# Two modulated layers: recurrent mixing, windowed attention, and routed expert networks

A Trainium2 kernel in raw Bass, and a series of changes to it. Each change is traced through the code, then its result is given.

The kernel runs eight batch items, one per trip of a `Fori` loop that each of the five engines executes on its own queue. The sync engine loads `x` and stores it back, the tensor engine multiplies and transposes into eight PSUM banks, the Vector and Scalar engines evacuate those banks, and GpSimd does normalisation scales and products in SBUF. A prologue prepares the modulation gates on the Vector engine and counts them in `mod_done`. Many buffers are views of shared tensors such as `rows`, `region` and `hh`, so they are reused within one trip. All ordering between engines comes from explicit semaphores, whose wait values inside the loop are computed from the trip index `b` and the position inside the trip.

## The inputs

The reference program's inputs, by name, type and shape:

~~~text
L0_attn_x: float32 [8, 512, 128]
L0_attn_ddlerp_w: float32 [128, 128]
L0_attn_mix_r: float32 [128]
L0_attn_mix_k: float32 [128]
L0_attn_mix_v: float32 [128]
L0_attn_mix_g: float32 [128]
L0_attn_mix_w: float32 [128]
L0_attn_r_w: float32 [128, 128]
L0_attn_k_w: float32 [128, 128]
L0_attn_v_w: float32 [128, 128]
L0_attn_g_w: float32 [128, 128]
L0_attn_w_w: float32 [128, 128]
L0_attn_out_w: float32 [128, 128]
L0_attn_gn_weight: float32 [128]
L0_attn_gn_bias: float32 [128]
L0_ffn_ln_scale: float32 [128]
L0_ffn_ln_bias: float32 [128]
L0_ffn_gate_w: float32 [8, 128]
L0_ffn_Wg: float32 [8, 128, 256]
L0_ffn_Wu: float32 [8, 128, 256]
L0_ffn_Wd: float32 [8, 256, 128]
L0_ffn_sWg: float32 [128, 256]
L0_ffn_sWu: float32 [128, 256]
L0_ffn_sWd: float32 [256, 128]
L0_c: float32 [8, 128]
L0_wmod: float32 [128, 768]
L1_attn_pos_emb: float32 [1024, 128]
L1_attn_global_memory: float32 [1, 64, 128]
L1_attn_conv_w: float32 [128, 128, 4]
L1_attn_conv_b: float32 [128]
L1_attn_gate_w: float32 [256, 128]
L1_attn_gate_b: float32 [128]
L1_attn_out_w: float32 [128, 128]
L1_attn_out_b: float32 [128]
L1_ffn_Wgate: float32 [128, 8]
L1_ffn_bgate: float32 [8]
L1_ffn_W1: float32 [8, 128, 256]
L1_ffn_b1: float32 [8, 256]
L1_ffn_W2: float32 [8, 128, 256]
L1_ffn_b2: float32 [8, 256]
L1_ffn_Wg: float32 [8, 256, 256]
L1_ffn_bg: float32 [8, 256]
L1_ffn_Wl: float32 [8, 256, 256]
L1_ffn_bl: float32 [8, 256]
L1_ffn_W3: float32 [8, 256, 128]
L1_ffn_b3: float32 [8, 128]
L1_c: float32 [8, 128]
L1_wmod: float32 [128, 768]
~~~

## The kernel

This version passes the check below. Parts that the changes do not touch are left out, as marked.

~~~python
from contextlib import ExitStack
import concourse.bass as bass
from concourse import mybir
F32 = mybir.dt.float32
I32 = mybir.dt.int32
U32 = mybir.dt.uint32
ALU = mybir.AluOpType
ACT = mybir.ActivationFunctionType
AX = mybir.AxisListType.X
P = 128
NB, T = 8, 512
NT = T // P
H, DH = 16, 8
E, F = 8, 256
FC = F // P
WIN = 64
G = 64
HG = 4
NHG = H // HG
LN_EPS, GN_EPS, ROUTE_EPS = 1e-5, 0.00064, 1e-5
DECAY = 0.5 * 0.6065306597126334
RSQRT_MAGIC = 0x5F3759DF
(V_MIXR, V_MIXK, V_MIXV, V_MIXG, V_MIXW, V_GNW, V_GNB, V_LNS, V_LNB, V_CONVB, V_GATEB, V_B1) = range(12)
V_B2, V_BG, V_BL = V_B1 + E * FC, V_B1 + 2 * E * FC, V_B1 + 3 * E * FC
NV = V_B1 + 4 * E * FC
C_ID, C_CEN, C_AVG, C_HEAD, C_IOTA = 0, P, 2 * P, 3 * P, 3 * P + H
NC = C_IOTA + E
W_DD, W_R, W_K, W_V, W_G, W_W, W_O = range(7)
M_GA, M_GB, M_SB, M_CB = range(4)
def build(nc, io):
    nc.disable_value_cache = True
    with ExitStack() as ctx:
        def sb(name, shape, dt=F32):
            return ctx.enter_context(nc.sbuf_tensor(name, shape, dt))
        def sem(name):
            return ctx.enter_context(nc.semaphore(name))
        bank = [ctx.enter_context(nc.psum_tensor(f"bank{i}", [P, 512], F32)) for i in range(8)]
# ... lines 38 to 43 left out
        wrep = sb("wrep", [P, 2, DH, P])
        cT = sb("cT", [P, 2, NB])
        siluc = sb("siluc", [P, 2, NB])
        modT = sb("modT", [P, 2, 4, NB])
        modbc0 = sb("modbc0", [P, 4, NB, P])
        modbc1 = sb("modbc1", [P, 2, NB, P])
        modbc = (modbc0, modbc1)
        gnv = sb("gnv", [P, 3])
# ... lines 52 to 77 left out
        rows = sb("rows", [P, 12, T])
        dT, tT, eT, aT_, bT_, xr, xv, kS, dec, gs, tg, y1 = (rows[:, i, :] for i in range(12))
        gm = rows[:, 5:9, :].rearrange("p a (c k) -> p (a c) k", k=2 * G)
        eT2 = rows[:, 9:11, :].rearrange("p a (c k) -> p a c k", c=HG)
        region = sb("region", [P, H, T])
        xm = region
        silubc = region[:, 8:12, :].rearrange("p a (c k) -> p (a c) k", k=P).rearrange("p (l b) k -> p l b k", l=2)
        wmod = region[:, 12:15, :].rearrange("p a t -> p (a t)").rearrange("p (l n) -> p l n", l=2)
        lnb_bc = region[:, 15, 0:P]
        kv, st, rS, pr = (region[:, 2 * i:2 * i + 2, :] for i in range(4))
        s_sb = region[:, 0:3, :]
        a_sb = region[:, 4:8, :].rearrange("p (a c) t -> p a c t", a=2)
        o_sb = region[:, 8:12, :].rearrange("p (a c) t -> p a c t", a=2)
        gnr = sb("gnr", [P, 3, NT * H])
        owg = sb("owg", [P, P])
        obg = sb("obg", [1, P])
        lg = sb("lg", [P, NT, E])
        srt, ex = sb("srt", [P, NT, E]), sb("ex", [P, NT, E])
        idx = sb("idx", [P, NT, E], U32)
        idxf = sb("idxf", [P, NT, E])
        rsm = sb("rsm", [P, 6, NT])
        oh = sb("oh", [P, 2, NT, E])
        wf = sb("wf", [P, NT, E])
        wfT = rows[0:E, 0, :]
        vaug = sb("vaug", [P, NT, H, DH + 1])
        gaug = sb("gaug", [P, H, DH + 1])
        eG = hh[:, :, :].rearrange("p a (h k) -> p a h k", h=HG)
        eL = sb("eL", [P, 2, HG, P])
        eS = (eG, eL)
        mx = sb("mx", [P, 2, HG])
        pvn = y1[:, 0:2 * P].rearrange("p (s h c) -> p s h c", s=2, h=H)
        rec = sb("rec", [P, 2, H])
        lgT = rows[:, 3:5, :]
        names = ("settled load_w load_x stored silu_c silu_bc mod_mm mod_ev mod_done prep_p prep_v small_mm small_ev "
                 "a_st1 a_rs1 a_xh1 a_tr a_hT a_d a_dd a_t1 a_t2 a_e a_A a_B a_xr a_xv a_k a_kS a_z a_tz a_dec a_g "
                 "a_tg a_gs a_vrep a_rrep a_kv a_scan a_rS a_pr a_acc a_sq a_gn a_on a_onT a_y1 a_owg a_y a_proj a_x "
                 "a_st2 a_rs2 a_xh2 a_h2 a_st3 a_rs3 a_h2p a_h2T a_lg r0 r0d r0x "
                 "b_uv b_su b_a b_y b_acc b_x "
                 "c_st1 c_rs1 c_xh1 c_tr c_hT c_xT c_conv c_comp c_gaug_t c_gaug c_gm c_xm c_va_t c_va "
                 "c_S c_mx c_sub c_exp c_tr2 c_ev c_pv c_rec c_nrm c_ntr c_nev c_gate c_tm c_dl c_mix c_oT c_owg "
                 "c_proj c_x c_st2 c_rs2 c_xh2 c_h2p c_h2T c_lg r1 r1d r1x r1t r1w "
                 "d_p d_ac d_pr d_y d_acc d_x").split()
        S = {n: sem(n) for n in names}
        R_STEPS = (21, 20)
        block = ctx.enter_context(nc.Block())
        def bc(ap, n, axis):
            ap = ap.unsqueeze(axis)
            shape = list(ap.shape)
            shape[axis] = n
            return ap.to_broadcast(shape)
        PAIRS = [("up", 0, c) for c in range(FC)]
        for e in range(E):
            if e + 1 < E:
                PAIRS += [("up", e + 1, c) for c in range(FC)]
            PAIRS += [("gl", e, c) for c in range(FC)]
        loads = [(consts[:, :], io["consts"]), (vecs[:, :], io["vecs"]), (cT[:, :, :], io["cT"]),
                 (wmod[:, :, :], io["wmod"]), (wa0[:, :, :], io["wa0"]), (gate0[:, :], io["gate0"]),
                 (gatec[:, 1, :], io["gate1"]), (rbias[:, 1, :], io["bgate"].partition_broadcast(P)),
                 (w0u[:, :, :], io["w0u"]), (w0v[:, :, :], io["w0v"]), (w0d[:, :, :, :], io["w0d"]),
                 (posT[:, :], io["posT"]), (convw[:, :, :], io["convw"]), (gtT[:, G:2 * G], io["gmT"]),
                 (gwT[:, :, :], io["gwT"]), (wo1[:, :], io["wo1"]), (outb[:, :], io["outb"]),
                 (w1a[:, :, :], io["w1a"]), (w1b[:, :, :], io["w1b"]), (w1g[:, :, :, :], io["w1g"]),
                 (w1l[:, :, :, :], io["w1l"]), (w1d[:, :, :, :], io["w1d"]), (b3[:, :], io["b3"])]
        xin = io["x"].rearrange("b (t p) d -> b p t d", p=P)
        xout = io["out"].rearrange("b (t p) d -> b p t d", p=P)
        SCALE = float(DH) ** -0.5
        STEP_OF, total_steps = {}, 0
        for u in range(NT * 2 * NHG):
            total_steps += 1 if (u // NHG) % 2 == 0 else 2
            STEP_OF[u] = total_steps
        def settled(eng):
            eng.sem_inc(S["settled"], 1)
        @block.sync
        def _(sp):
            for dst, src in loads:
                sp.dma_start(dst, src).then_inc(S["load_w"], 16)
            with sp.Fori(0, NB) as b:
                sp.wait_ge(S["stored"], b * 16)
                sp.dma_start(x[:, :, :], xin[bass.ds(b, 1), :, :, :].squeeze(0)).then_inc(S["load_x"], 16)
                sp.wait_ge(S["d_x"], b * 2 + 2)
                sp.dma_start(xout[bass.ds(b, 1), :, :, :].squeeze(0), x[:, :, :]).then_inc(S["stored"], 16)
            sp.wait_ge(S["stored"], NB * 16)
        X = x[:, :, :]
        Xf = X.rearrange("p t d -> p (t d)")
        @block.vector
        def _(v):
            V = nc.vector
            def ln_stats(src, s, b):
                for t in range(NT):
                    V.bn_stats(stats[:, t, :], src[:, t, :]).then_inc(S[s], 1)
                v.wait_ge(S[s], b * 8 + 4)
                settled(v)
                for t in range(NT):
                    V.bn_aggr(mv[:, t, :], stats[:, t, :]).then_inc(S[s], 1)
                v.wait_ge(S[s], b * 8 + 8)
            def router(layer, b, eps):
                s = S[f"r{layer}"]
                n = [0]
                def link(ins, wait=True):
                    n[0] += 1
                    ins.then_inc(s, 1)
                    if wait:
                        v.wait_ge(s, b * R_STEPS[layer] + n[0])
                ps = bank[2][:, 0:NT * E].rearrange("p (t e) -> p t e", e=E)
                v.wait_ge(S["a_lg" if layer == 0 else "c_lg"], b + 1)
                if layer == 0:
                    v.wait_ge(S["a_rs3"], 2 * b + 2)
                    link(V.tensor_tensor(lg[:, :, :], ps, bc(rstd[:, :], E, 2), ALU.mult))
                    link(V.tensor_tensor(lg[:, :, :], lg[:, :, :], bc(rbias[:, 0, :], NT, 1), ALU.add))
                else:
                    link(V.tensor_tensor(lg[:, :, :], ps, bc(rbias[:, 1, :], NT, 1), ALU.add))
                settled(v)
                for t in range(NT):
                    link(V.max(srt[:, t, :], lg[:, t, :]), wait=t == NT - 1)
                settled(v)
                for t in range(NT):
                    link(V.max_index(idx[:, t, :], srt[:, t, :], lg[:, t, :]), wait=t == NT - 1)
# ... lines 195 to 208 left out
                assert n[0] == R_STEPS[layer]
            v.wait_ge(S["load_w"], 16 * len(loads))
            V.memset(nhalf[:, :], -0.5).then_inc(S["prep_v"], 1)
            V.memset(ones1[:, :], 1.0).then_inc(S["prep_v"], 1)
            V.memset(hT[:, 0:1], 0.0).then_inc(S["prep_v"], 1)
            V.memset(vaug[:, :, :, :], 1.0).then_inc(S["prep_v"], 1)
            V.memset(gaug[:, :, :], 1.0).then_inc(S["prep_v"], 1)
            V.memset(eL[:, :, :, :], 0.0).then_inc(S["prep_v"], 1)
            for i, (w, m) in enumerate(((W_K, V_MIXK), (W_G, V_MIXG), (W_W, V_MIXW))):
                V.tensor_scalar(wmix[:, i, :], wa0[:, w, :], vecs[:, m:m + 1], None, ALU.mult).then_inc(S["prep_v"], 1)
            for i, w in enumerate((W_R, W_V)):
                for j in range(DH):
                    src = wa0[:, w, :].rearrange("p (h c) -> p h c", c=DH)[:, :, j]
                    V.tensor_copy(wrep[:, i, j, :].rearrange("p (h c) -> p h c", c=DH), bc(src, DH, 2)).then_inc(S["prep_v"], 1)
            V.tensor_scalar(gnv[:, 0:2], vecs[:, V_GNW:V_GNB + 1], 0.5, None, ALU.mult).then_inc(S["prep_v"], 1)
            V.tensor_scalar(gnv[:, 2:3], vecs[:, V_GATEB:V_GATEB + 1], 0.5, None, ALU.mult).then_inc(S["prep_v"], 1)
            V.tensor_copy(lnb_bc, vecs[:, V_LNB:V_LNB + 1].to_broadcast([P, P])).then_inc(S["prep_v"], 1)
            V.tensor_scalar(gatetmp[:, :], gate0[:, :], vecs[:, V_LNS:V_LNS + 1], None, ALU.mult).then_inc(S["prep_v"], 1)
            v.wait_ge(S["silu_c"], 2)
            for l in range(2):
                V.tensor_copy(silubc[:, l, :, :], bc(siluc[:, l, :], P, 2)).then_inc(S["silu_bc"], 1)
            v.wait_ge(S["small_mm"], 1)
            V.tensor_tensor(gatec[:, 0, :], gatetmp[:, :], bank[7][:, 0:E], ALU.subtract).then_inc(S["small_ev"], 1)
            V.tensor_copy(rbias[:, 0, :], bank[7][:, E:2 * E]).then_inc(S["small_ev"], 1)
            mT = bank[7][:, 64:64 + 8 * NB].rearrange("p (l k b) -> p l k b", l=2, k=4)
            V.tensor_copy(modT[:, :, 0:4:2, :], mT[:, :, 0:4:2, :]).then_inc(S["small_ev"], 1)
            V.tensor_scalar(modT[:, :, 1:4:2, :], mT[:, :, 1:4:2, :], 1.0, None, ALU.add).then_inc(S["small_ev"], 1)
            for l in range(2):
                for b in range(NB):
                    n = l * NB + b
                    nk = 4 - 2 * l
                    v.wait_ge(S["mod_mm"], n + 1)
                    V.tensor_copy(modbc[l][:, :, b, :],
                                  bank[n % 2][:, 0:nk * P].rearrange("p (k d) -> p k d", k=nk)).then_inc(S["mod_ev"], 1)
            v.wait_ge(S["mod_ev"], 2 * NB)
            V.tensor_scalar(modbc0[:, M_CB, :, :], modbc0[:, M_CB, :, :], 1.0, None, ALU.add).then_inc(S["mod_done"], 1)
            n = 1
            for l in range(2):
                for k in (M_GA, M_GB):
                    g = modbc[l][:, k, :, :]
                    sg = region[:, 0:2, :].rearrange("p a (b d) -> p (a b) d", d=P)
                    V.tensor_scalar(sg, g, 0.0, 2.0, ALU.is_ge, ALU.mult).then_inc(S["mod_done"], 1)
                    v.wait_ge(S["mod_done"], n + 1)
                    mg = region[:, 2:4, :].rearrange("p a (b d) -> p (a b) d", d=P)
                    V.scalar_tensor_tensor(out=mg, in0=g, scalar=-1.0, in1=g, op0=ALU.mult, op1=ALU.max).then_inc(S["mod_done"], 1)
                    v.wait_ge(S["mod_done"], n + 2)
                    V.tensor_scalar(mg, mg, 0.25, None, ALU.max).then_inc(S["mod_done"], 1)
                    v.wait_ge(S["mod_done"], n + 3)
                    V.scalar_tensor_tensor(out=g, in0=sg, scalar=-1.0, in1=mg, op0=ALU.add, op1=ALU.mult).then_inc(S["mod_done"], 1)
                    v.wait_ge(S["mod_done"], n + 4)
                    n += 4
            with v.Fori(0, NB) as b:
                v.wait_ge(S["load_x"], 16 * b + 16)
                ln_stats(X, "a_st1", b)
                v.wait_ge(S["a_hT"], b + 1)
# ... lines 264 to 294 left out
                def link(ins):
                    n[0] += 1
                    ins.then_inc(S["a_gn"], 1)
                    v.wait_ge(S["a_gn"], b * 16 + n[0])
# ... lines 299 to 325 left out
                def sum_expert(e):
                    v.wait_ge(S["b_y"], b * (E + 1) + e + 1)
                    if e:
                        v.wait_ge(S["b_acc"], b * (E + 1) * NT + e * NT)
                    for t in range(NT):
                        y = bank[6 + e % 2][:, t * P:(t + 1) * P]
                        if e == 0:
                            V.tensor_copy(acc[:, t, :], y).then_inc(S["b_acc"], 1)
                        else:
                            V.scalar_tensor_tensor(out=acc[:, t, :], in0=y, scalar=wf[:, t, e - 1:e], in1=acc[:, t, :],
                                                   op0=ALU.mult, op1=ALU.add).then_inc(S["b_acc"], 1)
                for e in range(E + 1):
                    for c in range(FC):
                        q = e * FC + c
                        v.wait_ge(S["b_su"], b * (E + 1) * FC + q + 1)
                        V.tensor_tensor(a_sb[:, e % 2, c, :], s_sb[:, q % 3, :], bank[2 * (q % 3) + 1][:, :],
                                        ALU.mult).then_inc(S["b_a"], 1)
                    if e:
                        sum_expert(e - 1)
                sum_expert(E)
                v.wait_ge(S["b_acc"], (b + 1) * (E + 1) * NT)
                V.tensor_tensor(acc, acc, modbc[0][:, M_GB, bass.ds(b, 1), :].to_broadcast([P, NT, P]),
                                ALU.mult).then_inc(S["b_x"], 1)
                v.wait_ge(S["b_x"], 2 * b + 1)
                V.tensor_tensor(X, X, acc, ALU.add).then_inc(S["b_x"], 1)
                v.wait_ge(S["b_x"], 2 * b + 2)
                ln_stats(X, "c_st1", b)
                v.wait_ge(S["c_hT"], b + 1)
                V.tensor_tensor(hT[:, 1:T + 1], y1, posT[:, :], ALU.add).then_inc(S["c_xT"], 1)
                xT = hT[:, 1:T + 1]
                v.wait_ge(S["c_comp"], b + 1)
                V.tensor_tensor(gm[:, :, :], bc(gtT[:, :], H, 1), bc(headmask, 2 * G, 2), ALU.mult).then_inc(S["c_gm"], 1)
                NU = NT * 2 * NHG
                def unit(u):
                    t, src, hg = u // (2 * NHG), (u // NHG) % 2, u % NHG
                    n = b * NU + u
                    ps = bank[u % 3][:, :].rearrange("p (h k) -> p h k", h=HG)
                    v.wait_ge(S["c_S"], n + 1)
                    if src == 0:
                        V.tensor_reduce(mx[:, u % 2, :], ps, axis=AX, op=ALU.max).then_inc(S["c_mx"], 1)
                        parts = [(0, P, 0, P)]
                    else:
                        V.tensor_reduce(mx[0:WIN, u % 2, :], ps[0:WIN, :, 0:WIN], axis=AX, op=ALU.max).then_inc(S["c_mx"], 1)
                        V.tensor_reduce(mx[WIN:P, u % 2, :], ps[WIN:P, :, WIN:P], axis=AX, op=ALU.max).then_inc(S["c_mx"], 1)
                        parts = [(0, WIN, 0, WIN), (WIN, P, WIN, P)]
                    v.wait_ge(S["c_mx"], b * NT * 3 * NHG + STEP_OF[u])
                    if ring_back[u]:
                        v.wait_ge(S["c_tr2"], n - ring_back[u] + 1)
                    for (p0, p1, k0, k1) in parts:
                        V.tensor_tensor(eS[src][p0:p1, u % 2, :, k0:k1], ps[p0:p1, :, k0:k1],
                                        bc(mx[p0:p1, u % 2, :], k1 - k0, 2), ALU.subtract).then_inc(S["c_sub"], 1)
                def norm_tile(t):
                    v.wait_ge(S["c_pv"], b * NU + (t + 1) * 2 * NHG)
                    pv = bank[5 + t % 2][:, 0:2 * H * (DH + 1)].rearrange("p (s h c) -> p s h c", s=2, h=H)
                    V.reciprocal(rec[:, :, :], pv[:, :, :, DH]).then_inc(S["c_rec"], 1)
                    v.wait_ge(S["c_rec"], b * NT + t + 1)
                    if t:
                        v.wait_ge(S["c_ntr"], b * NT + t)
                    for s in range(2):
                        V.tensor_tensor(pvn[:, s, :, :], pv[:, s, :, 0:DH], bc(rec[:, s, :], DH, 2),
                                        ALU.mult).then_inc(S["c_nrm"], 1)
                ring_back = {}
                for u in range(NU):
                    prev = [w for w in range(u) if (w // NHG) % 2 == (u // NHG) % 2 and w % 2 == u % 2]
                    ring_back[u] = u - prev[-1] if prev else 0
                for u in range(NU):
                    unit(u)
                    if u % (2 * NHG) == 2 and u > 2:
                        norm_tile(u // (2 * NHG) - 1)
                norm_tile(NT - 1)
                v.wait_ge(S["c_tm"], b + 1)
                v.wait_ge(S["c_dl"], b + 1)
                V.scalar_tensor_tensor(out=eT, in0=tT, scalar=1.0, in1=dT, op0=ALU.add,
                                       op1=ALU.mult).then_inc(S["c_mix"], 1)
                v.wait_ge(S["c_mix"], b + 1)
                V.scalar_tensor_tensor(out=aT_, in0=eT, scalar=0.5, in1=lgT[:, 0, :], op0=ALU.mult,
                                       op1=ALU.add).then_inc(S["c_oT"], 1)
                v.wait_ge(S["c_proj"], b + 1)
                V.tensor_tensor(Xf, Xf, bank[7][:, :], ALU.add).then_inc(S["c_x"], 1)
                v.wait_ge(S["c_x"], b + 1)
                ln_stats(X, "c_st2", b)
                router(1, b, 0.0)
                v.wait_ge(S["r1t"], b + 1)
                V.tensor_copy(wfT, bank[3][0:E, :]).then_inc(S["r1w"], 1)
                def sum_expert1(e):
                    v.wait_ge(S["d_y"], b * (E + 1) + e + 1)
                    if e:
                        v.wait_ge(S["d_acc"], b * (E + 1) * NT + e * NT)
                    for t in range(NT):
                        y = bank[6 + e % 2][:, t * P:(t + 1) * P]
                        if e == 0:
                            V.tensor_copy(acc[:, t, :], y).then_inc(S["d_acc"], 1)
                        else:
                            V.scalar_tensor_tensor(out=acc[:, t, :], in0=y, scalar=wf[:, t, e - 1:e], in1=acc[:, t, :],
                                                   op0=ALU.mult, op1=ALU.add).then_inc(S["d_acc"], 1)
                def product(p):
                    kind, e, c = PAIRS[p]
                    v.wait_ge(S["d_ac"], b * len(PAIRS) + p + 1)
                    first = bank[2 * (p % 3) + 1][:, :]
                    bcol = (V_B1 if kind == "up" else V_BL) + e * FC + c
                    dst = (a_sb if kind == "up" else o_sb)[:, e % 2, c, :]
                    V.scalar_tensor_tensor(out=dst, in0=first, scalar=vecs[:, bcol:bcol + 1], in1=s_sb[:, p % 3, :],
                                           op0=ALU.add, op1=ALU.mult).then_inc(S["d_pr"], 1)
                done = 0
                sum_expert1(0)
                for p in range(len(PAIRS)):
                    product(p)
                    if PAIRS[p][0] == "up" and PAIRS[p][2] == 1 and PAIRS[p][1] >= 2:
                        sum_expert1(PAIRS[p][1] - 1)
                        done = PAIRS[p][1] - 1
                for e in range(done + 1, E + 1):
                    sum_expert1(e)
                v.wait_ge(S["d_acc"], (b + 1) * (E + 1) * NT)
                V.tensor_tensor(acc, acc, modbc[1][:, M_GB, bass.ds(b, 1), :].to_broadcast([P, NT, P]),
                                ALU.mult).then_inc(S["d_x"], 1)
                v.wait_ge(S["d_x"], 2 * b + 1)
                V.tensor_tensor(X, X, acc, ALU.add).then_inc(S["d_x"], 1)
                v.wait_ge(S["d_x"], 2 * b + 2)
        @block.gpsimd
        def _(p):
            G_ = nc.gpsimd
            def ln_scale(s_stats, s_rs, b):
                p.wait_ge(S[s_stats], 8 * b + 8)
                settled(p)
                G_.tensor_scalar(veps[:, :], mv[:, :, 1], LN_EPS, None, ALU.add).then_inc(S[s_rs], 1)
                p.wait_ge(S[s_rs], 2 * b + 1)
                G_.tensor_tensor(rstd[:, :], veps[:, :], nhalf[:, :], ALU.pow).then_inc(S[s_rs], 1)
                p.wait_ge(S[s_rs], 2 * b + 2)
            def normalise(s_xh, b):
                for t in range(NT):
                    if t == 0:
                        settled(p)
                    G_.tensor_scalar(xh[:, t, :], x[:, t, :], mv[:, t, 0:1], rstd[:, t:t + 1], ALU.subtract,
                                     ALU.mult).then_inc(S[s_xh], 1)
            p.wait_ge(S["mod_done"], 17)
            with p.Fori(0, NB) as b:
                ln_scale("a_st1", "a_rs1", b)
                normalise("a_xh1", b)
                p.wait_ge(S["c_proj"], b)
                G_.tensor_tensor(owg[:, :], wa0[:, W_O, :], modbc0[:, M_GA, bass.ds(b, 1), :].squeeze(1), ALU.mult).then_inc(S["a_owg"], 1)
                p.wait_ge(S["a_tz"], b + 1)
                settled(p)
                G_.tensor_scalar(dec, dec, 1.0, DECAY, ALU.add, ALU.mult).then_inc(S["a_dec"], 1)
                for j in range(DH):
                    p.wait_ge(S["a_scan"], b * DH + j + 1)
                    p.wait_ge(S["a_rS"], b * DH + j + 1)
                    if j >= 2:
                        p.wait_ge(S["a_acc"], b * DH + j - 1)
                    G_.tensor_tensor(pr[:, j % 2, :], st[:, j % 2, :], rS[:, j % 2, :], ALU.mult).then_inc(S["a_pr"], 1)
                p.wait_ge(S["a_y1"], b + 1)
                p.wait_ge(S["a_gs"], b + 1)
                G_.tensor_tensor(y1, y1, gs, ALU.mult).then_inc(S["a_y"], 1)
                ln_scale("a_st2", "a_rs2", b)
                normalise("a_xh2", b)
                ln_scale("a_st3", "a_rs3", b)
                p.wait_ge(S["a_proj"], b + 1)
                ga1 = modbc1[:, M_GA, bass.ds(b, 1), :].squeeze(1)
                G_.tensor_tensor(owg[:, :], wo1[:, :], ga1, ALU.mult).then_inc(S["c_owg"], 1)
                G_.tensor_tensor(obg[:, :], outb[:, :], modbc1[0:1, M_GA, bass.ds(b, 1), :].squeeze(1), ALU.mult).then_inc(S["c_owg"], 1)
                ln_scale("c_st1", "c_rs1", b)
                normalise("c_xh1", b)
                p.wait_ge(S["c_xT"], b + 1)
                settled(p)
                for h in range(H):
                    G_.tensor_scalar(xm[:, h, :], hT[:, 1:T + 1], headmask[:, h:h + 1], None, ALU.mult).then_inc(S["c_xm"], 1)
                p.wait_ge(S["c_nev"], b * NT + NT)
                G_.tensor_tensor(dT, lgT[:, 1, :], lgT[:, 0, :], ALU.subtract).then_inc(S["c_dl"], 1)
                ln_scale("c_st2", "c_rs2", b)
                normalise("c_xh2", b)
        @block.scalar
        def _(a):
            A = nc.scalar
            a.wait_ge(S["load_w"], 16 * len(loads))
            for l in range(2):
                A.activation(siluc[:, l, :], cT[:, l, :], ACT.Silu).then_inc(S["silu_c"], 1)
            a.wait_ge(S["small_ev"], 4)
            a.wait_ge(S["prep_v"], 29)
            NU = NT * 2 * NHG
            def vec(i):
                return vecs[:, i:i + 1]
            with a.Fori(0, NB) as b:
                def modcol(l, k):
                    return modT[:, l, k, bass.ds(b, 1)]
                a.wait_ge(S["a_tr"], b + 1)
                A.activation(hT[:, 1:T + 1], bank[0][:, :], ACT.Identity, scale=modcol(0, 1), bias=modcol(0, 0)).then_inc(S["a_hT"], 1)
                a.wait_ge(S["a_dd"], b + 1)
                A.activation(tT, bank[1][:, :], ACT.Tanh).then_inc(S["a_t1"], 1)
                a.wait_ge(S["a_t1"], b + 1)
                A.activation(tT, tT, ACT.Tanh, scale=0.5).then_inc(S["a_t2"], 1)
                a.wait_ge(S["a_k"], b + 1)
                A.activation(kS, bank[0][:, :], ACT.Copy).then_inc(S["a_kS"], 1)
                a.wait_ge(S["a_z"], b + 1)
                A.activation(dec, bank[1][:, :], ACT.Tanh, scale=0.5).then_inc(S["a_tz"], 1)
                a.wait_ge(S["a_g"], b + 1)
                A.activation(tg, bank[2][:, :], ACT.Tanh, scale=0.5).then_inc(S["a_tg"], 1)
                for j in range(DH):
# ... lines 522 to 545 left out
                def exps(u):
                    src = (u // NHG) % 2
                    parts = [(0, P, 0, P)] if src == 0 else [(0, WIN, 0, WIN), (WIN, P, WIN, P)]
                    a.wait_ge(S["c_sub"], b * NT * 3 * NHG + STEP_OF[u])
                    for (p0, p1, k0, k1) in parts:
                        e_ = eS[src][p0:p1, u % 2, :, k0:k1]
                        A.activation(e_, e_, ACT.Exp, scale=SCALE).then_inc(S["c_exp"], 1)
                def evac(u):
                    a.wait_ge(S["c_tr2"], b * NU + u + 1)
                    if u >= 2:
                        a.wait_ge(S["c_pv"], b * NU + u - 1)
                    A.activation(eT2[:, u % 2, :, :], bank[3 + u % 2][:, :].rearrange("p (h k) -> p h k", h=HG),
                                 ACT.Copy).then_inc(S["c_ev"], 1)
                def mixed_T(t):
                    a.wait_ge(S["c_ntr"], b * NT + t + 1)
                    A.activation(lgT[:, :, t * P:(t + 1) * P], bank[7][:, 0:2 * P].rearrange("p (s k) -> p s k", s=2),
                                 ACT.Copy).then_inc(S["c_nev"], 1)
# ... lines 563 to 576 left out
                for n, (kind, e, c) in enumerate(PAIRS):
                    a.wait_ge(S["d_p"], b * len(PAIRS) + n + 1)
                    if kind == "up":
                        A.activation(s_sb[:, n % 3, :], bank[2 * (n % 3)][:, :], ACT.Identity,
                                     bias=vec(V_B2 + e * FC + c)).then_inc(S["d_ac"], 1)
                    else:
                        A.activation(s_sb[:, n % 3, :], bank[2 * (n % 3)][:, :], ACT.Silu,
                                     bias=vec(V_BG + e * FC + c)).then_inc(S["d_ac"], 1)
        @block.tensor
        def _(t_):
            M = nc.tensor.matmul
            def tile(i):
                return slice(i * P, (i + 1) * P)
            def transposes(out_bank, src):
                for t in range(NT):
                    ins = nc.tensor.transpose(out_bank[:, tile(t)], src[:, t, :], ident)
                return ins
            t_.wait_ge(S["load_w"], 16 * len(loads))
            t_.wait_ge(S["prep_v"], 29)
            t_.wait_ge(S["silu_c"], 2)
            M(bank[7][:, 0:E], avg, gatetmp[:, :], start=True, stop=True)
            M(bank[7][:, E:2 * E], lnb_bc, gate0[:, :], start=True, stop=True)
            for l in range(2):
                for k, chunk in enumerate((0, 1, 3, 4)):
                    o = 64 + (l * 4 + k) * NB
                    ins = M(bank[7][:, o:o + NB], wmod[:, l, tile(chunk)], siluc[:, l, :], start=True, stop=True)
            ins.then_inc(S["small_mm"], 1)
            t_.wait_ge(S["silu_bc"], 2)
            for n in range(2 * NB):
                l, b = n // NB, n % NB
                if n >= 2:
                    t_.wait_ge(S["mod_ev"], n - 1)
                for k, chunk in enumerate((2, 5, 3, 4)[:4 - 2 * l]):
                    ins = M(bank[n % 2][:, tile(k)], silubc[:, l, b, :], wmod[:, l, tile(chunk)], start=True, stop=True)
                ins.then_inc(S["mod_mm"], 1)
            t_.wait_ge(S["mod_done"], 17)
            NU = NT * 2 * NHG
            with t_.Fori(0, NB) as b:
                t_.wait_ge(S["a_xh1"], 4 * b + 4)
                transposes(bank[0], xh).then_inc(S["a_tr"], 1)
                t_.wait_ge(S["a_hT"], b + 1)
                M(bank[1][:, :], wa0[:, W_DD, :], hT[:, 0:T], start=True, stop=True).then_inc(S["a_dd"], 1)
                def mixed(out, w, i, s):
                    M(out[:, :], wa0[:, w, :], aT_, start=True, stop=False)
                    M(out[:, :], wmix[:, i, :], bT_, start=False, stop=True).then_inc(S[s], 1)
                t_.wait_ge(S["a_B"], b + 1)
                mixed(bank[0], W_K, 0, "a_k")
                mixed(bank[1], W_W, 2, "a_z")
                mixed(bank[2], W_G, 1, "a_g")
                t_.wait_ge(S["a_xr"], b + 1)
                def accumulate(j):
                    t_.wait_ge(S["a_pr"], b * DH + j + 1)
                    for t in range(NT):
                        ins = M(bank[7][:, tile(t)], pr[:, j % 2, tile(t)], center, start=(j == 0 and t == 0),
                                stop=(j == DH - 1 and t == NT - 1), skip_group_check=True)
                    ins.then_inc(S["a_acc"], 1)
                for j in range(DH):
                    if j >= 2:
                        t_.wait_ge(S["a_kv"], b * DH + j - 1)
                    M(bank[3 + j % 2][:, :], wrep[:, 1, j, :], xv, start=True, stop=True).then_inc(S["a_vrep"], 1)
                    if j >= 2:
                        t_.wait_ge(S["a_rS"], b * DH + j - 1)
                    M(bank[5 + j % 2][:, :], wrep[:, 0, j, :], xr, start=True, stop=True).then_inc(S["a_rrep"], 1)
                    if j:
                        accumulate(j - 1)
                accumulate(DH - 1)
                t_.wait_ge(S["a_on"], b + 1)
                transposes(bank[0], xh).then_inc(S["a_onT"], 1)
                def project(src, layer):
                    for t in range(NT):
                        ins = M(bank[7][:, tile(t)], src[:, tile(t)], owg[:, :], start=True, stop=layer == 0)
                        if layer == 1:
                            ins = M(bank[7][:, tile(t)], ones1[:, :], obg[:, :], start=False, stop=True)
                    return ins
# ... lines 651 to 655 left out
                def logits(layer):
                    for t in range(NT):
                        ins = M(bank[2][:, t * E:(t + 1) * E], h2T[:, tile(t)], gatec[:, layer, :], start=True, stop=True)
                    return ins
                t_.wait_ge(S["a_h2T"], b + 1)
                logits(0).then_inc(S["a_lg"], 1)
                def up(e):
                    for c in range(FC):
                        q = e * FC + c
                        if q == 1:
                            t_.wait_ge(S["r0"], b * R_STEPS[0] + 1)
                        if q >= 3:
                            t_.wait_ge(S["b_a"], b * (E + 1) * FC + q - 2)
                        M(bank[2 * (q % 3)][:, :], w0u[:, e, tile(c)], h2T, start=True, stop=True)
                        M(bank[2 * (q % 3) + 1][:, :], w0v[:, e, tile(c)], h2T, start=True, stop=True).then_inc(S["b_uv"], 1)
                def down(n, src, w, s_acc):
                    if n >= 2:
                        t_.wait_ge(S[s_acc], b * (E + 1) * NT + (n - 1) * NT)
                    for t in range(NT):
                        for c in range(FC):
                            ins = M(bank[6 + n % 2][:, tile(t)], src[:, c, tile(t)], w[:, c, :], start=c == 0, stop=c == FC - 1)
                    return ins
# ... lines 678 to 696 left out
                def scores(u):
                    t, src, hg = u // (2 * NHG), (u // NHG) % 2, u % NHG
                    if u >= 3:
                        t_.wait_ge(S["c_sub"], b * NT * 3 * NHG + STEP_OF[u - 3])
                    q = hT[:, 1 + t * P:1 + (t + 1) * P]
                    if src == 0:
                        keys = gm[:, hg * HG:(hg + 1) * HG, :]
                    else:
                        if t == 0:
                            t_.wait_ge(S["c_xm"], b * H + (hg + 1) * HG)
                        keys = xm[:, hg * HG:(hg + 1) * HG, tile(t)]
                    M(bank[u % 3][:, :], q, keys, start=True, stop=True).then_inc(S["c_S"], 1)
                def turn(u):
                    src = (u // NHG) % 2
                    t_.wait_ge(S["c_exp"], b * NT * 3 * NHG + STEP_OF[u])
                    if u >= 2:
                        t_.wait_ge(S["c_ev"], b * NU + u - 1)
                    for h in range(HG):
                        ins = nc.tensor.transpose(bank[3 + u % 2][:, tile(h)], eS[src][:, u % 2, h, :], ident)
                    ins.then_inc(S["c_tr2"], 1)
                def values(u):
                    t, src, hg = u // (2 * NHG), (u // NHG) % 2, u % NHG
                    t_.wait_ge(S["c_ev"], b * NU + u + 1)
                    for h in range(HG):
                        head = hg * HG + h
                        o = (src * H + head) * (DH + 1)
                        val = gaug[:, head, :] if src == 0 else vaug[:, t, head, :]
                        ins = M(bank[5 + t % 2][:, o:o + DH + 1], eT2[:, u % 2, h, :], val, start=True, stop=True)
                    ins.then_inc(S["c_pv"], 1)
                def turn_out(t):
                    t_.wait_ge(S["c_nrm"], b * 2 * NT + 2 * t + 2)
                    if t:
                        t_.wait_ge(S["c_nev"], b * NT + t)
                    for s in range(2):
                        ins = nc.tensor.transpose(bank[7][:, tile(s)], pvn[:, s, :, :].rearrange("p h c -> p (h c)"), ident)
                    ins.then_inc(S["c_ntr"], 1)
# ... lines 733 to 748 left out
                t_.wait_ge(S["c_oT"], b + 1)
                project(aT_, 1).then_inc(S["c_proj"], 1)
                t_.wait_ge(S["c_xh2"], 4 * b + 4)
                transposes(bank[1], xh).then_inc(S["c_h2p"], 1)
                t_.wait_ge(S["c_h2T"], b + 1)
                logits(1).then_inc(S["c_lg"], 1)
                def pair(n):
                    kind, e, c = PAIRS[n]
                    if n >= 3:
                        t_.wait_ge(S["d_pr"], b * len(PAIRS) + n - 2)
                    second, first = bank[2 * (n % 3)], bank[2 * (n % 3) + 1]
                    if kind == "up":
# ... lines 761 to 780 left out
                for e in range(E):
# ... lines 782 to 784 left out
                    if e:
                        t_.wait_ge(S["d_pr"], b * len(PAIRS) + at["gl", e - 1, FC - 1] + 1)
                        down(e, o_sb[:, (e - 1) % 2, :, :], w1d[:, e - 1, :, :], "d_acc").then_inc(S["d_y"], 1)
                    t_.wait_ge(S["d_pr"], b * len(PAIRS) + at["up", e, FC - 1] + 1)
                    for c in range(FC):
                        pair(at["gl", e, c])
                t_.wait_ge(S["d_pr"], (b + 1) * len(PAIRS))
                down(E, o_sb[:, (E - 1) % 2, :, :], w1d[:, E - 1, :, :], "d_acc").then_inc(S["d_y"], 1)
def kernel(**inputs):
# ... lines 794 to 797 left out
    C = np.ascontiguousarray
# ... lines 799 to 802 left out
    ins["consts"] = C(np.concatenate([eye, eye - group / DH, np.full((P, P), 1.0 / P, np.float32),
                                      np.kron(np.eye(H, dtype=np.float32), np.ones((DH, 1), np.float32)),
                                      np.tile(np.arange(E, dtype=np.float32), (P, 1))], axis=1).astype(np.float32))
# ... lines 806 to 834 left out
    io = {n: nc.dram_tensor("in_" + n, a.shape, F32, kind="ExternalInput").ap() for n, a in ins.items()}
    io["out"] = nc.dram_tensor("out_x", (NB, T, P), F32, kind="ExternalOutput").ap()
# ... lines 837 to 840 left out
~~~

## The check

Each version is built for the chip and then run in the instruction-level simulator with its race detector on. The run must end, and the outputs must be finite and agree with the reference within bounds. A version can fail by a data race (a PSUM bank conflict among them), a semaphore race, a deadlock, NaN or inf, wrong values, a read of memory that it has not written, or a refusal by the build. The simulator fills memory that was never written with NaN and refuses most reads of bytes that still belong to an earlier tile.

## Change 1, to the kernel above

~~~diff
--- before.py
+++ after.py
@@ -146,17 +146,18 @@
             total_steps += 1 if (u // NHG) % 2 == 0 else 2
             STEP_OF[u] = total_steps
         def settled(eng):
-            eng.sem_inc(S["settled"], 1)
+            eng.wait_ge(S["load_w"], 16 * len(loads))
         @block.sync
         def _(sp):
             for dst, src in loads:
                 sp.dma_start(dst, src).then_inc(S["load_w"], 16)
+            sp.sem_inc(S["stored"], 16)
             with sp.Fori(0, NB) as b:
-                sp.wait_ge(S["stored"], b * 16)
+                sp.wait_ge(S["stored"], b * 16 + 16)
                 sp.dma_start(x[:, :, :], xin[bass.ds(b, 1), :, :, :].squeeze(0)).then_inc(S["load_x"], 16)
                 sp.wait_ge(S["d_x"], b * 2 + 2)
                 sp.dma_start(xout[bass.ds(b, 1), :, :, :].squeeze(0), x[:, :, :]).then_inc(S["stored"], 16)
-            sp.wait_ge(S["stored"], NB * 16)
+            sp.wait_ge(S["stored"], NB * 16 + 16)
         X = x[:, :, :]
         Xf = X.rearrange("p t d -> p (t d)")
         @block.vector
@@ -461,7 +462,6 @@
             with p.Fori(0, NB) as b:
                 ln_scale("a_st1", "a_rs1", b)
                 normalise("a_xh1", b)
-                p.wait_ge(S["c_proj"], b)
                 G_.tensor_tensor(owg[:, :], wa0[:, W_O, :], modbc0[:, M_GA, bass.ds(b, 1), :].squeeze(1), ALU.mult).then_inc(S["a_owg"], 1)
                 p.wait_ge(S["a_tz"], b + 1)
                 settled(p)
~~~

The change makes `settled` wait on `load_w` instead of incrementing a semaphore, raises `stored` by 16 before the loop with its waits moved up to match, and drops the `c_proj` wait before the `owg` write. Two things are to be checked: whether the earlier layer-1 `project` reads of `owg` are ordered before that write, and whether each `stored` wait holds only once the preceding store has landed.

The layer-1 reads of `owg` are in `project(aT_, 1).then_inc(S["c_proj"], 1)`, with one increment per trip on the last matmul. The Trainium skill's TensorE page states that matmuls complete in program order, so `c_proj` at b covers those reads for trips 0 to b-1. In trip b-1 the Vector engine waits for that value at `v.wait_ge(S["c_proj"], b + 1)`, and only then runs `ln_stats(X, "c_st2", b)`. Near the end of the same trip GpSimd runs `ln_scale("c_st2", "c_rs2", b)`, which waits for all eight `c_st2` increments. The `owg` write of trip b follows on GpSimd, so it stays ordered through `c_st2`.

`sp.sem_inc(S["stored"], 16)` supplies the first 16, and each of the eight stores adds 16. Trip b waits for `b * 16 + 16`, which is the 16 plus b complete stores, with one store in flight. The final wait of 144 equals 16 + 8 * 16. The new `settled` waits for 23 * 16 = 368 on `load_w`, a count already reached before the prologue's work starts.

Verdict: it passes the check.

Result: the version passed the check.

## Change 2, to the kernel above

~~~diff
--- before.py
+++ after.py
@@ -464,7 +464,6 @@
                 p.wait_ge(S["c_proj"], b)
                 G_.tensor_tensor(owg[:, :], wa0[:, W_O, :], modbc0[:, M_GA, bass.ds(b, 1), :].squeeze(1), ALU.mult).then_inc(S["a_owg"], 1)
                 p.wait_ge(S["a_tz"], b + 1)
-                settled(p)
                 G_.tensor_scalar(dec, dec, 1.0, DECAY, ALU.add, ALU.mult).then_inc(S["a_dec"], 1)
                 for j in range(DH):
                     p.wait_ge(S["a_scan"], b * DH + j + 1)
@@ -485,7 +484,6 @@
                 ln_scale("c_st1", "c_rs1", b)
                 normalise("c_xh1", b)
                 p.wait_ge(S["c_xT"], b + 1)
-                settled(p)
                 for h in range(H):
                     G_.tensor_scalar(xm[:, h, :], hT[:, 1:T + 1], headmask[:, h:h + 1], None, ALU.mult).then_inc(S["c_xm"], 1)
                 p.wait_ge(S["c_nev"], b * NT + NT)
@@ -609,7 +607,7 @@
                 for k, chunk in enumerate((2, 5, 3, 4)[:4 - 2 * l]):
                     ins = M(bank[n % 2][:, tile(k)], silubc[:, l, b, :], wmod[:, l, tile(chunk)], start=True, stop=True)
                 ins.then_inc(S["mod_mm"], 1)
-            t_.wait_ge(S["mod_done"], 17)
+            t_.wait_ge(S["mod_done"], 13)
             NU = NT * 2 * NHG
             with t_.Fori(0, NB) as b:
                 t_.wait_ge(S["a_xh1"], 4 * b + 4)
~~~

The change removes the `settled` calls before the `dec` and `xm` operations on GpSimd and lowers the tensor engine's `mod_done` wait from 17 to 13. Two things are to be checked: whether the `a_tz` and `c_xT` waits alone order the producers of `dec` and `hT` before those operations, and whether everything the tensor engine touches after its wait is ordered behind the prologue writes it depends on.

`settled` consists of `eng.sem_inc(S["settled"], 1)`, which makes its engine wait for nothing. The Scalar engine writes `dec` in the activation that carries `.then_inc(S["a_tz"], 1)`, once per trip, and GpSimd still passes `p.wait_ge(S["a_tz"], b + 1)` before using it. The Vector engine writes `hT[:, 1:T + 1]` in the addition that carries `.then_inc(S["c_xT"], 1)`, and `p.wait_ge(S["c_xT"], b + 1)` still stands before the `xm` loop. Both increments sit on the producing instruction, so they fire on its completion.

`mod_done` gets 1 increment and then four for each of four gates, 17 in all. At 13 only `M_GB` of layer 1 is open, worked through `region[:, 0:4, :]`. The tensor engine's next line in the loop is `t_.wait_ge(S["a_xh1"], 4 * b + 4)`. GpSimd raises `a_xh1` only after its own `p.wait_ge(S["mod_done"], 17)`. The tensor engine therefore touches nothing in the loop before the seventeenth increment.

Verdict: it passes the check.

Result: the version passed the check.

## Change 3, to the kernel above

~~~diff
--- before.py
+++ after.py
@@ -446,18 +446,15 @@
             G_ = nc.gpsimd
             def ln_scale(s_stats, s_rs, b):
                 p.wait_ge(S[s_stats], 8 * b + 8)
-                settled(p)
                 G_.tensor_scalar(veps[:, :], mv[:, :, 1], LN_EPS, None, ALU.add).then_inc(S[s_rs], 1)
                 p.wait_ge(S[s_rs], 2 * b + 1)
                 G_.tensor_tensor(rstd[:, :], veps[:, :], nhalf[:, :], ALU.pow).then_inc(S[s_rs], 1)
                 p.wait_ge(S[s_rs], 2 * b + 2)
             def normalise(s_xh, b):
                 for t in range(NT):
-                    if t == 0:
-                        settled(p)
                     G_.tensor_scalar(xh[:, t, :], x[:, t, :], mv[:, t, 0:1], rstd[:, t:t + 1], ALU.subtract,
                                      ALU.mult).then_inc(S[s_xh], 1)
-            p.wait_ge(S["mod_done"], 17)
+            p.wait_ge(S["mod_done"], 13)
             with p.Fori(0, NB) as b:
                 ln_scale("a_st1", "a_rs1", b)
                 normalise("a_xh1", b)
~~~

The change removes the `settled` calls from `ln_scale` and `normalise` and lowers GpSimd's `mod_done` wait from 17 to 13. Two things are to be checked: whether every part of `modbc0` and `modbc1` that GpSimd reads is final before its reads, and whether the remaining waits in `ln_scale` order `mv`, `veps` and `rstd` before their readers.

GpSimd reads `modbc0` at `M_GA` for the first `owg` product, and `modbc1` at `M_GA` for the second `owg` and for `obg`. `mod_done` counts 1 for `M_CB`, then four steps per gate in the order layer 0 `M_GA`, layer 0 `M_GB`, layer 1 `M_GA`, layer 1 `M_GB`. The fourth step of a gate writes its final value, so these end at 5, 9, 13 and 17. Both `M_GA` parts are final at 13. In addition, GpSimd's first wait in the loop is on `a_st1`, which the Vector engine raises after its own `v.wait_ge(S["mod_done"], n + 4)` with n = 13, which is 17.

`ln_stats` gives four increments from `bn_stats` and four from `bn_aggr`, so `p.wait_ge(S[s_stats], 8 * b + 8)` holds once all of `mv` is written. The `veps` addition raises `s_rs` to `2 * b + 1`, waited for before the power. The power raises it to `2 * b + 2`, waited for before `normalise` reads `rstd`. The removed `settled` was a bare increment and held none of these edges.

Verdict: it passes the check.

Result: the version passed the check.

## Change 4, on top of change 1

~~~diff
--- before.py
+++ after.py
@@ -146,7 +146,7 @@
             total_steps += 1 if (u // NHG) % 2 == 0 else 2
             STEP_OF[u] = total_steps
         def settled(eng):
-            eng.wait_ge(S["load_w"], 16 * len(loads))
+            eng.sem_inc(S["settled"], 1)
         @block.sync
         def _(sp):
             for dst, src in loads:
@@ -462,6 +462,7 @@
             with p.Fori(0, NB) as b:
                 ln_scale("a_st1", "a_rs1", b)
                 normalise("a_xh1", b)
+                p.wait_ge(S["c_proj"], b)
                 G_.tensor_tensor(owg[:, :], wa0[:, W_O, :], modbc0[:, M_GA, bass.ds(b, 1), :].squeeze(1), ALU.mult).then_inc(S["a_owg"], 1)
                 p.wait_ge(S["a_tz"], b + 1)
                 settled(p)
~~~

The change makes `settled` increment its own semaphore again and restores the `c_proj` wait before the `owg` write, leaving `stored` raised by 16 before the loop. Two things are to be checked: whether each `stored` wait, counting that increment, holds only once the preceding store has landed, and whether the `c_proj` wait can be met in every iteration and covers the last layer-1 read of `owg`.

The sync engine runs `sp.sem_inc(S["stored"], 16)` before its loop, and each store adds 16 on completion. Trip b waits for `b * 16 + 16`: trip 0 is satisfied by the early 16, and trip 7 needs 16 + 7 * 16 = 128, which is seven complete stores. The next store is issued only behind that wait, so one store at a time is in flight and no later one can fill the count. The last line waits for `NB * 16 + 16` = 144, equal to 16 + 8 * 16, so the eighth store has landed too.

`c_proj` gets one increment per trip, on the last matmul of `project(aT_, 1)`. Matmuls complete in program order, so that increment follows all layer-1 reads of `owg`. `p.wait_ge(S["c_proj"], b)` asks for 0 in trip 0 and for b increments in trip b, all from earlier trips. The Vector engine needed the same count in trip b-1 before `ln_stats(X, "c_st2", b)`, and GpSimd's `ln_scale` waited on that. The value is present when GpSimd arrives.

Verdict: it passes the check.

Result: the version passed the check.

## Change 5, on top of change 4

~~~diff
--- before.py
+++ after.py
@@ -157,7 +157,7 @@
                 sp.dma_start(x[:, :, :], xin[bass.ds(b, 1), :, :, :].squeeze(0)).then_inc(S["load_x"], 16)
                 sp.wait_ge(S["d_x"], b * 2 + 2)
                 sp.dma_start(xout[bass.ds(b, 1), :, :, :].squeeze(0), x[:, :, :]).then_inc(S["stored"], 16)
-            sp.wait_ge(S["stored"], NB * 16 + 16)
+            sp.wait_ge(S["stored"], NB * 16)
         X = x[:, :, :]
         Xf = X.rearrange("p t d -> p (t d)")
         @block.vector
~~~

The change lowers the sync engine's final `stored` wait from `NB * 16 + 16` to `NB * 16`, while the increment of 16 before the loop stays. Two things are to be checked: whether the reload of `x` in each iteration still follows completion of the previous store, and whether the last store to `xout` is known to have landed when the kernel ends.

`stored` starts its loop at 16, from `sp.sem_inc(S["stored"], 16)`, and each store adds 16. The wait in the loop is unchanged at `b * 16 + 16`. Trip b needs 16 plus b complete stores, and only one store is in flight, so `x` is reloaded only after the previous store has landed.

Over the whole run the count goes to 16 + 8 * 16 = 144. The last line now waits for `NB * 16` = 128. Trip 7 already needed 7 * 16 + 16 = 128 at its top, before the eighth store was issued. The final wait therefore passes at once, whatever the eighth store has done.

The Trainium skill's DMA page states that only the full 16 of a transfer means that all its data has landed. The increments from 128 to 144 belong to the eighth store, and the sync engine's last wait does not reach them. The program ends with that store's completion unobserved, so the last item of `xout` is not known to be written: a race on `stored`.

Verdict: it fails with a semaphore race.

Result: the version failed with a semaphore race.

~~~text
SemaphoreRace: The program ends on core 0 but no engine of the core is ordered after these semaphore increments. Wait for each on core 0 before the program ends (a plain Pool drain also waits for Pool's own DMAs):
  semaphore $103 stored: SP (I-100) (incremented it to 144)
~~~
